# A change to a kernel

A Trainium2 kernel in Tile for eight cores. Each change is traced through the code before it is run; then its result is given, and at the end why.

## The inputs

From the reference program:

~~~python
kernel_name = 'mk_adj_resnorm_d1_adj_512_d124f0'
_drawn_inputs = setup_float32
def setup_float32(seed: int = 0):
    np.random.seed(seed)
    _w = jnp.asarray
    def _rec_inputs():
        import jax
        import jax.numpy as jnp
        _gk = jax.random.key(0)
        x = -0.0005963 + 1.001 * jax.random.normal(jax.random.fold_in(_gk, 1), (3327, 512), jnp.float32)
        _w = (1.0 + jnp.arange(3327, dtype=jnp.float32)) ** -0.5
        _w = _w / _w.mean()
        _pij = jnp.clip(0.00480914 * _w[:, None] * _w[None, :], 0.0, 1.0)
        _a = jax.random.uniform(jax.random.fold_in(_gk, 2), (3327, 3327)) < _pij
        _af = _a.astype(jnp.float32)
        adj = _af
        return x, adj
    x, adj = _rec_inputs()
    def _L0_gnn_setup():
        import jax, jax.numpy as jnp
        import numpy as np
        N = 6144
        D_IN = 512
        D_OUT = 512
        DENSITY = 0.005
        key = jax.random.key(0)
        ks = jax.random.split(key, 12)
        x = jax.random.normal(ks[0], (N, D_IN), dtype=jnp.float32)
        adj_a = (jax.random.uniform(ks[1], (N, N)) < DENSITY).astype(jnp.float32)
        adj_b = (jax.random.uniform(ks[2], (N, N)) < DENSITY).astype(jnp.float32)
        W_sa = jax.random.normal(ks[3], (D_IN, D_OUT), dtype=jnp.float32) * (1.414 / np.sqrt(D_IN + D_OUT))
        a_sa = jax.random.normal(ks[4], (1, 2 * D_OUT), dtype=jnp.float32) * (1.414 / np.sqrt(1 + 2 * D_OUT))
        stdv = 1.0 / np.sqrt(D_OUT)
        W_gcnb = jax.random.uniform(ks[5], (D_IN, D_OUT), minval=-stdv, maxval=stdv, dtype=jnp.float32)
        b_gcnb = jax.random.uniform(ks[6], (D_OUT,), minval=-stdv, maxval=stdv, dtype=jnp.float32)
        s = 1.0 / np.sqrt(2 * D_IN)
        Wa = jax.random.uniform(ks[7], (1, 2 * D_IN), minval=-s, maxval=s, dtype=jnp.float32)
        ba = jax.random.uniform(ks[8], (1,), minval=-s, maxval=s, dtype=jnp.float32)
        Wb = jax.random.uniform(ks[9], (1, 2 * D_IN), minval=-s, maxval=s, dtype=jnp.float32)
        bb = jax.random.uniform(ks[10], (1,), minval=-s, maxval=s, dtype=jnp.float32)
        return {'x': x, 'adj_a': adj_a, 'adj_b': adj_b, 'W_sa': W_sa, 'a_sa': a_sa, 'W_gcnb': W_gcnb, 'b_gcnb': b_gcnb, 'Wa': Wa, 'ba': ba, 'Wb': Wb, 'bb': bb}
    _L0_gnn_all = _L0_gnn_setup()
    _L0_gnn_in = {k: v for k, v in _L0_gnn_all.items() if k in ('W_sa', 'a_sa', 'W_gcnb', 'b_gcnb', 'Wa', 'ba', 'Wb', 'bb', )}
    del _L0_gnn_all
    return {
        "x": x,
        "adj": adj,
        "L0_gnn_W_sa": _L0_gnn_in["W_sa"],
        "L0_gnn_a_sa": _L0_gnn_in["a_sa"],
        "L0_gnn_W_gcnb": _L0_gnn_in["W_gcnb"],
        "L0_gnn_b_gcnb": _L0_gnn_in["b_gcnb"],
        "L0_gnn_Wa": _L0_gnn_in["Wa"],
        "L0_gnn_ba": _L0_gnn_in["ba"],
        "L0_gnn_Wb": _L0_gnn_in["Wb"],
        "L0_gnn_bb": _L0_gnn_in["bb"],
    }
def setup_float32(seed=0):
    import zlib
    import numpy as np
    out = dict(_drawn_inputs(seed))
    spreads = {}
    factors = {'L0_gnn_a_sa': 3.283, 'L0_gnn_b_gcnb': 21.63, 'L0_gnn_Wa': 3.196}
    for name, (base, spread) in spreads.items():
        noise = np.random.default_rng([zlib.crc32(name.encode()), seed]).standard_normal(out[name].shape)
        drawn = base * np.exp(spread * noise) if base else spread * noise
        out[name] = jnp.asarray(drawn.astype(out[name].dtype))
    for name, factor in factors.items():
        out[name] = (out[name] * factor).astype(out[name].dtype)
    return out
def setup_inputs():
    return {k: jnp.asarray(v).astype(jnp.bfloat16) for k, v in setup_float32(0).items()}
~~~

## The kernel

This version passes the check below.

~~~python
from contextlib import ExitStack
from concourse import bass, mybir
from concourse.expressions import smax, smin
N = 3327
D = 512
NB = 26
RI = 416
JG = 832
TILES = [(0, 128), (128, 128), (256, 96), (352, 64)]
XCH = [(0, 4), (4, 8), (8, 14), (14, 20), (20, 26)]
ACH = [(0, 8), (8, 16), (16, 26)]
F32 = mybir.dt.float32
BF = mybir.dt.bfloat16
I16 = mybir.dt.int16
AF = mybir.ActivationFunctionType
OP = mybir.AluOpType
ET = mybir.EngineType
def input_shard_spec():
    return {}
def kernel(tc, ins, outs):
    with ExitStack() as es:
        body(tc, ins, outs, es)
def body(tc, ins, outs, es):
    nc = tc.nc
    x, adj = ins["x"], ins["adj"]
    wsa, asa = ins["L0_gnn_W_sa"], ins["L0_gnn_a_sa"]
    wg, bg = ins["L0_gnn_W_gcnb"], ins["L0_gnn_b_gcnb"]
    Wa, ba, Wb, bb = ins["L0_gnn_Wa"], ins["L0_gnn_ba"], ins["L0_gnn_Wb"], ins["L0_gnn_bb"]
    out = outs[0]
    def jbase(a):
        return JG * a - (1 if a >= 1 else 0)
    big = es.enter_context(tc.sbuf_pool(name="big", bufs=1))
    wk = es.enter_context(tc.sbuf_pool(name="wk", bufs=2))
    sm = es.enter_context(tc.sbuf_pool(name="sm", bufs=1))
    ps_misc = es.enter_context(tc.psum_pool(name="ps_misc", bufs=1))
    ps_st = es.enter_context(tc.psum_pool(name="ps_st", bufs=2))
    ps_acc = es.enter_context(tc.psum_pool(name="ps_acc", bufs=1))
    es.enter_context(tc.manual_schedule(engines={ET.PE, ET.DVE, ET.Activation, ET.Pool, ET.SP}))
    xs = big.tile([128, NB, D], BF, name="xs")
    adjn = big.tile([128, 13, JG], BF, name="adjn")
    at = big.tile([128, NB, RI], BF, name="at")
    ex = big.tile([128, NB, RI], BF, name="ex")
    ws = big.tile([128, 4, D], BF, name="ws")
    wgs = big.tile([128, 4, D], BF, name="wgs")
    bg_b = sm.tile([128, D], BF, name="bg_b")
    arow = sm.tile([8, 128], BF, name="arow")
    wrow = sm.tile([16, 128], BF, name="wrow")
    gbias = sm.tile([128, 2], BF, name="gbias")
    ident_f = sm.tile([128, 128], F32, name="ident_f")
    ident = sm.tile([128, 128], BF, name="ident")
    ones_f = sm.tile([128, 1], F32, name="ones_f")
    acc = sm.tile([128, 2, RI], F32, name="acc")
    nc.gpsimd.memset(ident_f[:], 1.0)
    nc.gpsimd.affine_select(out=ident_f[:], in_=ident_f[:], compare_op=OP.is_equal, fill=0.0,
                            base=0, pattern=[[-1, 128]], channel_multiplier=1)
    nc.vector.tensor_copy(ident[:], ident_f[:])
    mhalf = sm.tile([128, 1], F32, name="mhalf")
    nc.gpsimd.memset(ones_f[:], 1.0)
    nc.gpsimd.memset(mhalf[:], -0.5)
    nc.scalar.dma_start(out=ws[:], in_=wsa[:, :].rearrange("(t p) o -> p t o", p=128))
    nc.scalar.dma_start(out=arow[:, :], in_=asa[0, :].rearrange("(t p) -> t p", p=128))
    nc.scalar.preload_act_table(AF.Exp)
    def load_x(eng, c):
        b0, b1 = XCH[c]
        for a in range(4):
            r0 = jbase(a) + 32 * b0
            eng.dma_start(
                out=xs[32 * a:32 * a + 32, b0:b1, :],
                in_=x[r0:r0 + 32 * (b1 - b0), :].rearrange("(b c) d -> c b d", c=32))
    def load_adj(eng, c):
        b0, b1 = ACH[c]
        for a in range(4):
            c0 = jbase(a) + 32 * b0
            eng.dma_start(
                out=adjn[32 * a:32 * a + 32, :, 32 * b0:32 * b1],
                in_=adj[bass.ds(st, RI), c0:c0 + 32 * (b1 - b0)].rearrange("(g r) c -> r g c", r=32))
    pid = nc.sync.partition_id()
    st = nc.sync.snap(smax(smin(pid * RI - smin(pid >> 1, 1), 7 * RI - 1), 0), min_val=0, max_val=7 * RI - 1)
    xo = []
    for t, (i0, n) in enumerate(TILES):
        xt = sm.tile([128, D], BF, name=f"xo{t}")
        nc.sync.dma_start(out=xt[:n, :], in_=x[bass.ds(st + i0, n), :])
        xo.append(xt)
    load_adj(nc.sync, 0)
    load_x(nc.sync, 0)
    load_x(nc.sync, 1)
    load_adj(nc.sync, 1)
    load_x(nc.sync, 2)
    load_adj(nc.sync, 2)
    load_x(nc.sync, 3)
    load_x(nc.sync, 4)
    nc.sync.dma_start(out=wgs[:], in_=wg[:, :].rearrange("(t p) o -> p t o", p=128))
    nc.sync.dma_start(out=wrow[0:8, :], in_=Wa[0, :].rearrange("(t p) -> t p", p=128))
    nc.sync.dma_start(out=wrow[8:16, :], in_=Wb[0, :].rearrange("(t p) -> t p", p=128))
    nc.sync.dma_start(out=gbias[:, 0:1], in_=ba[None, :].partition_broadcast(128))
    nc.sync.dma_start(out=gbias[:, 1:2], in_=bb[None, :].partition_broadcast(128))
    nc.sync.dma_start(out=bg_b[:], in_=bg[None, :].partition_broadcast(128))
    pwm = ps_misc.tile([128, 128], F32, name="pm")
    for _ in range(36):
        nc.tensor.matmul(pwm[:, :], ident[:, :], ident[:, :], start=True, stop=True)
    av = sm.tile([128, 8], BF, name="av")
    aw = sm.tile([128, 16], BF, name="aw")
    wtt = sm.tile([128, 4, D], BF, name="wtt")
    xT = sm.tile([128, 4, RI], BF, name="xT")
    pw = ps_misc.tile([128, 1024], BF, name="pm")
    nc.tensor.transpose(pw[:, :8], arow[:, :], ident[:8, :8])
    nc.scalar.copy(av[:], pw[:, :8])
    for q in range(2):
        pq = ps_st.tile([128, 2, D], BF, name="pst")
        for k in range(2):
            for dt in range(4):
                ot = 2 * q + k
                nc.tensor.transpose(pq[:, k, 128 * dt:128 * dt + 128], ws[:, dt, 128 * ot:128 * ot + 128], ident[:, :])
        if q == 0:
            nc.scalar.copy(wtt[:, 0:2, :], pq[:])
        else:
            nc.vector.tensor_copy(wtt[:, 2:4, :], pq[:])
    for h in range(2):
        pt = ps_acc.tile([128, 2, D], BF, name=f"psA{h}")
        for k in range(2):
            dt = 2 * h + k
            for t, (i0, n) in enumerate(TILES):
                nc.tensor.transpose(pt[:, k, i0:i0 + n], xo[t][:n, 128 * dt:128 * dt + 128], ident[:n, :n])
        if h == 0:
            nc.scalar.copy(xT[:, 0:2, :], pt[:, :, :RI])
        else:
            nc.vector.tensor_copy(xT[:, 2:4, :], pt[:, :, :RI])
    pv = ps_misc.tile([128, 4, 2], F32, name="pm")
    for dt in range(4):
        for ot in range(4):
            nc.tensor.matmul(pv[:, dt, :], wtt[:, ot, 128 * dt:128 * dt + 128], av[:, ot:ot + 5:4],
                             start=(ot == 0), stop=(ot == 3))
    vhl = sm.tile([128, 4, 2, 2], BF, name="vhl")
    nc.vector.tensor_copy(vhl[:, :, :, 0], pv[:])
    nc.vector.tensor_tensor(vhl[:, :, :, 1], pv[:], vhl[:, :, :, 0], OP.subtract)
    psA = [ps_acc.tile([128, D], F32, name=f"psA{dt}") for dt in range(4)]
    def mm_a(b, dt):
        nc.tensor.matmul(psA[dt][:, :RI], xs[:, b, 128 * dt:128 * dt + 128], at[:, b, :],
                         start=(b == 0), stop=(b == NB - 1))
    def mm_a4(b):
        for dt in range(4):
            mm_a(b, dt)
    def transpose_adj(b):
        nc.vector.transpose(
            at[:, b:b + 2, :].rearrange("p b (g r) -> p g b r", r=32),
            adjn[:, :, 32 * b:32 * b + 64].rearrange("p g (b r) -> p g b r", r=32))
    psr = ps_misc.tile([32, 13, 2], F32, name="pm")
    for q in range(13):
        for dt in range(4):
            nc.tensor.matmul(psr[:, q, :], xT[:, dt, 32 * q:32 * q + 32], vhl[:, dt, 1, :],
                             start=(dt == 0), stop=(dt == 3))
    srm = sm.tile([32, 13], F32, name="srm")
    srh = sm.tile([32, 13], F32, name="srh")
    nc.vector.memset(adjn[32:64, :, 0:1], 0.0)
    transpose_adj(0)
    nc.vector.tensor_copy(srh[:], psr[:, :, 0])
    nc.vector.tensor_tensor(srm[:], srh[:], psr[:, :, 1], OP.add)
    srg = sm.tile([32, 8, 13], F32, name="srg")
    with tc.collective(replica_groups=[list(range(8))], shared_outs=[srg[:]], sems=1) as cc:
        (recv,) = cc.sems
        inc = cc.remote_dma_broadcast_einops(srg[:], srm[:], remote_sem=recv, repeat="R p f -> S p R f")
        cc.wait_inc(recv, inc, acquire=[srg[:]])
    for b in range(2, 12, 2):
        transpose_adj(b)
    psl = ps_misc.tile([128, D], F32, name="pm")
    for k in range(8):
        nc.tensor.matmul(psl[:, :RI], vhl[:, k // 2, 0, k % 2:k % 2 + 1].to_broadcast([128, 128]), xT[:, k // 2, :],
                         start=(k == 0), stop=(k == 7))
    slb = sm.tile([128, RI], F32, name="slb")
    nc.scalar.mul(slb[:], psl[:, :RI], 0.99)
    for b in range(12):
        mm_a4(b)
    sr = sm.tile([128, NB], F32, name="sr")
    sr01 = sm.tile([128, NB], F32, name="sr01")
    sr99 = sm.tile([128, NB], F32, name="sr99")
    srm01 = sm.tile([128, NB], F32, name="srm01")
    for a in range(4):
        nc.scalar.copy(sr[32 * a:32 * a + 32, :].rearrange("p (h f) -> p h f", h=2), srg[:, 2 * a:2 * a + 2, :])
    nc.vector.tensor_scalar(sr99[:], sr[:], 0.99, None, OP.mult)
    nc.vector.tensor_scalar(sr01[:], sr[:], 0.01, None, OP.mult)
    nc.vector.tensor_scalar(srm01[:], sr[:], -0.01, None, OP.mult)
    y2 = sm.tile([128, 4, RI], BF, name="y2")
    half = sm.tile([128, 2], F32, name="half")
    gates, bts, eps = [], [], []
    def make_e(b0):
        tmp = wk.tile([128, 2, RI], F32, name="tmp")
        mk = wk.tile([128, 2, RI], I16, name="mk")
        b = b0 + 1
        nc.vector.tensor_scalar(tmp[:, 0, :], slb[:], sr[:, b0:b0 + 1], sr01[:, b0:b0 + 1], OP.add, OP.max)
        nc.scalar.activation(tmp[:, 1, :], slb[:], AF.Relu, bias=sr99[:, b:b + 1], scale=1.0)
        nc.scalar.activation(ex[:, b0, :], tmp[:, 0, :], AF.Exp, scale=-1.0)
        nc.scalar.activation(ex[:, b, :], tmp[:, 1, :], AF.Exp, bias=srm01[:, b:b + 1], scale=-1.0)
        nc.vector.tensor_scalar(mk[:], at[:, b0:b0 + 2, :], 0.0, -1.0, OP.not_equal, OP.mult)
        return mk
    def mask_e(b0, mk):
        e16 = ex[:, b0:b0 + 2, :].bitcast(I16)
        nc.vector.tensor_tensor(e16, e16, mk[:], OP.bitwise_and)
        if b0 == 0:
            nc.gpsimd.tensor_copy(acc[:], ex[:, b0:b0 + 2, :])
        else:
            nc.gpsimd.tensor_tensor(acc[:], acc[:], ex[:, b0:b0 + 2, :], OP.add)
    def mm_e(pe, b, i0, n):
        for dt in range(4):
            nc.tensor.matmul(pe[:, dt, :], xs[:, b, 128 * dt:128 * dt + 128], ex[:, b, i0:i0 + n],
                             start=(b == 0 and dt == 0), stop=(b == NB - 1), skip_group_check=True)
    pes = [ps_acc.tile([128, 4, TILES[0][1]], F32, name="psE")]
    def stage_b_pe(t, pgall):
        i0, n = TILES[t]
        pb = ps_st.tile([128, D], F32, name="pst")
        for dt in range(4):
            nc.tensor.matmul(pb[:n, :], y2[:, dt, i0:i0 + n], wgs[:, dt, :], start=(dt == 0), stop=(dt == 3))
        pg = pgall[:, t, :]
        for dt in range(4):
            nc.tensor.matmul(pg[:n, 2:3], xT[:, dt, i0:i0 + n], vhl[:, dt, 0, 0:1], start=(dt == 0), stop=(dt == 3))
        for dt in range(4):
            nc.tensor.matmul(pg[:n, 0:2], xT[:, dt, i0:i0 + n], aw[:, 4 + dt:13 + dt:8], start=(dt == 0), stop=False)
        for dt in range(4):
            nc.tensor.matmul(pg[:n, 0:2], y2[:, dt, i0:i0 + n], aw[:, dt:9 + dt:8], start=False, stop=(dt == 3))
        return pb, pg
    def stage_b_post(t, pb, pg):
        i0, n = TILES[t]
        g = sm.tile([128, 2], F32, name=f"g{t}")
        for q in range(2):
            nc.scalar.activation(g[:n, q:q + 1], pg[:n, q:q + 1], AF.Tanh, bias=half[:n, q:q + 1], scale=0.5)
        nc.vector.tensor_scalar(g[:n, :], g[:n, :], 0.5, 0.5, OP.mult, OP.add)
        ep = sm.tile([128, 1], F32, name=f"ep{t}")
        nc.scalar.activation(ep[:n, :], pg[:n, 2:3], AF.Exp, scale=0.01)
        bt = sm.tile([128, D], F32, name=f"bt{t}")
        nc.scalar.activation(bt[:n, :], pb[:n, :], AF.Copy, scale=g[:n, 1:2])
        nc.vector.scalar_tensor_tensor(bt[:n, :], bg_b[:n, :], g[:n, 1:2], bt[:n, :], OP.mult, OP.add)
        eps.append(ep)
        gates.append(g)
        bts.append(bt)
    prev = None
    sb = {}
    for k in range(13):
        mk = make_e(2 * k)
        if k < 7:
            transpose_adj(12 + 2 * k)
            if k < 5:
                mm_a4(12 + 2 * k)
                mm_a4(13 + 2 * k)
            if k == 6:
                for dt in range(4):
                    for b in range(NB - 4, NB):
                        mm_a(b, dt)
                paw = ps_misc.tile([128, 16], BF, name="pm")
                nc.tensor.transpose(paw[:, :], wrow[:, :], ident[:16, :16])
        if prev is not None:
            mask_e(*prev)
        prev = (2 * k, mk)
        if k >= 2:
            for b in (2 * k - 4, 2 * k - 3):
                mm_e(pes[0], b, *TILES[0])
    mask_e(*prev)
    nc.scalar.copy(y2[:, 0, :], psA[0][:, :RI])
    nc.vector.tensor_copy(y2[:, 1, :], psA[1][:, :RI])
    nc.scalar.copy(y2[:, 2, :], psA[2][:, :RI])
    nc.vector.tensor_copy(y2[:, 3, :], psA[3][:, :RI])
    nc.scalar.copy(aw[:], paw[:])
    nc.vector.tensor_scalar(half[:], gbias[:], 0.5, None, OP.mult)
    for b in range(22, 26):
        mm_e(pes[0], b, *TILES[0])
    pgall = ps_acc.tile([128, 4, 4], F32, name="psA0")
    everys = [sm.tile([n, 8, D], BF, name=f"every{t}") for t, (i0, n) in enumerate(TILES)]
    cc = es.enter_context(tc.collective(replica_groups=[list(range(8))], shared_outs=[e[:] for e in everys], sems=4))
    sas = [sm.tile([128, 1], F32, name=f"sa{t}") for t in range(4)]
    def row_scales():
        pd = ps_misc.tile([128, 4], F32, name="pm")
        for t, (i0, n) in enumerate(TILES):
            for k in range(2):
                nc.tensor.matmul(pd[:n, t:t + 1], acc[:, k, i0:i0 + n], ones_f[:, 0:1], start=(k == 0), stop=(k == 1))
        for t, (i0, n) in enumerate(TILES):
            nc.vector.tensor_scalar(sas[t][:n, :], eps[t][:n, :], 1e-5, pd[:n, t:t + 1], OP.mult, OP.add)
        for t, (i0, n) in enumerate(TILES):
            nc.vector.reciprocal(sas[t][:n, :], sas[t][:n, :])
        for t, (i0, n) in enumerate(TILES):
            nc.vector.tensor_tensor(sas[t][:n, :], sas[t][:n, :], gates[t][:n, 0:1], OP.mult)
    def stage_a(t, pe):
        i0, n = TILES[t]
        last = t == 3
        y1a = wk.tile([128, 2, 128], BF, name="y1a")
        y1b = wk.tile([128, 2, 128], BF, name="y1b")
        nc.scalar.copy(y1a[:, :, :n], pe[:, 0:2, :])
        (nc.scalar.copy if last else nc.vector.tensor_copy)(y1b[:, :, :n], pe[:, 2:4, :])
        y1 = [y1a[:, 0, :n], y1a[:, 1, :n], y1b[:, 0, :n], y1b[:, 1, :n]]
        nh = 2 if last else 1
        w = D // nh
        cols = [slice(w * h, w * h + w) for h in range(nh)]
        pz = ps_st.tile([128, D], F32, name="pst")
        z = wk.tile([128, D], F32, name="z")
        y = wk.tile([128, D], F32, name="y")
        stt = sm.tile([128, nh, 6], F32, name=f"st{t}")
        for c in cols:
            for dt in range(4):
                nc.tensor.matmul(pz[:n, c], y1[dt], ws[:, dt, c], start=(dt == 0), stop=(dt == 3))
        for c in cols:
            nc.vector.scalar_tensor_tensor(z[:n, c], pz[:n, c], sas[t][:n, :], bts[t][:n, c], OP.mult, OP.add)
            nc.scalar.activation(z[:n, c], z[:n, c], AF.Tanh, scale=0.5)
        for c in cols:
            nc.vector.scalar_tensor_tensor(y[:n, c], z[:n, c], 0.5, xo[t][:n, c], OP.mult, OP.add)
        for h, c in enumerate(cols):
            nc.vector.bn_stats(stt[:n, h, :], y[:n, c])
        mv = sm.tile([128, 2], F32, name=f"mv{t}")
        nc.vector.bn_aggr(mv[:n, :], stt[:n, :, :])
        rs = sm.tile([128, 1], F32, name=f"rs{t}")
        nc.vector.tensor_scalar(rs[:n, :], mv[:n, 1:2], 1e-5, None, OP.add)
        nc.gpsimd.tensor_tensor(rs[:n, :], rs[:n, :], mhalf[:n, :], OP.pow)
        res = sm.tile([n, D], BF, name=f"res{t}")
        nc.vector.tensor_scalar(res[:, :], y[:n, :], mv[:n, 0:1], rs[:n, :], OP.subtract, OP.mult)
        every = everys[t]
        inc = cc.remote_dma_broadcast_einops(every[:], res[:], remote_sem=cc.sems[t], repeat="R p f -> S p R f")
        cc.wait_inc(cc.sems[t], inc, acquire=[every[:]])
        nc.sync.dma_start(out=out[i0:i0 + n, :], in_=every[:, 0, :])
        nc.sync.dma_start(out=out[RI:2 * RI, :][i0:i0 + n, :], in_=every[:, 1, :])
        nc.sync.dma_start(out=out[2 * RI - 1:N, :].rearrange("(r q) d -> q r d", r=6)[i0:i0 + n],
                          in_=every[:, 2:8, :])
    pe = pes[0]
    for t, (i0, n) in enumerate(TILES):
        if t == 0:
            continue
        prev_pe = pe
        pe = ps_acc.tile([128, 4, n], F32, name=f"psA{t}")
        for b in range(NB):
            mm_e(pe, b, i0, n)
            if t == 1 and b in (1, 4, 7, 10):
                u = (b - 1) // 3
                pbg = stage_b_pe(u, pgall)
                stage_b_post(u, *pbg)
            if t == 1 and b == 14:
                row_scales()
            if b == (15 if t == 1 else 5):
                stage_a(t - 1, prev_pe)
    stage_a(3, pe)
~~~

## The check

Each version is built for the chip and then run in the instruction-level simulator with its race detector on. The run must end, and the outputs must be finite and agree with the reference within bounds. A version can fail by a data race, a semaphore race, a deadlock, NaN or inf, wrong values, a read of memory that it has not written, or a refusal by the build. The simulator fills memory that was never written with NaN and refuses most reads of bytes that still belong to an earlier tile. Tile gives a tile its slot at its first write; tiles of one tag take their slots in the order in which the code first writes them, while other ready work may be reordered; a deadlock over slots is found when the kernel is built.

## Change 1, to the kernel above

~~~diff
--- before.py
+++ after.py
@@ -1,6 +1,8 @@
 from contextlib import ExitStack
 from concourse import bass, mybir
 from concourse.expressions import smax, smin
+from concourse.libnrt import PhysicalAddress, logical_to_physical_core_id
+from concourse.replica_groups import get_dma_mask_from_physical
 N = 3327
 D = 512
 NB = 26
@@ -262,8 +264,9 @@
     for b in range(22, 26):
         mm_e(pes[0], b, *TILES[0])
     pgall = ps_acc.tile([128, 4, 4], F32, name="psA0")
-    everys = [sm.tile([n, 8, D], BF, name=f"every{t}") for t, (i0, n) in enumerate(TILES)]
+    everys = [sm.tile([n, 7, D], BF, name=f"every{t}") for t, (i0, n) in enumerate(TILES)]
     cc = es.enter_context(tc.collective(replica_groups=[list(range(8))], shared_outs=[e[:] for e in everys], sems=4))
+    ress = []
     sas = [sm.tile([128, 1], F32, name=f"sa{t}") for t in range(4)]
     def row_scales():
         pd = ps_misc.tile([128, 4], F32, name="pm")
@@ -308,13 +311,7 @@
         nc.gpsimd.tensor_tensor(rs[:n, :], rs[:n, :], mhalf[:n, :], OP.pow)
         res = sm.tile([n, D], BF, name=f"res{t}")
         nc.vector.tensor_scalar(res[:, :], y[:n, :], mv[:n, 0:1], rs[:n, :], OP.subtract, OP.mult)
-        every = everys[t]
-        inc = cc.remote_dma_broadcast_einops(every[:], res[:], remote_sem=cc.sems[t], repeat="R p f -> S p R f")
-        cc.wait_inc(cc.sems[t], inc, acquire=[every[:]])
-        nc.sync.dma_start(out=out[i0:i0 + n, :], in_=every[:, 0, :])
-        nc.sync.dma_start(out=out[RI:2 * RI, :][i0:i0 + n, :], in_=every[:, 1, :])
-        nc.sync.dma_start(out=out[2 * RI - 1:N, :].rearrange("(r q) d -> q r d", r=6)[i0:i0 + n],
-                          in_=every[:, 2:8, :])
+        ress.append(res)
     pe = pes[0]
     for t, (i0, n) in enumerate(TILES):
         if t == 0:
@@ -332,3 +329,21 @@
             if b == (15 if t == 1 else 5):
                 stage_a(t - 1, prev_pe)
     stage_a(3, pe)
+    for arm in tc.SwitchCoreId([ET.Pool]):
+        rank = arm.logical % 8
+        phys = [logical_to_physical_core_id(arm.logical - rank + r, arm.node_id_4) for r in range(8)]
+        masks = [get_dma_mask_from_physical(phys[r], phys[0]) for r in range(8)]
+        root = PhysicalAddress.from_phys(phys[0], node_id=arm.node_id_4)
+        if rank == 0:
+            cc.wait_entry_barrier(synchronizes=[e[:] for e in everys])
+            for t in range(4):
+                cc.wait_inc(cc.sems[t], sum(m.bit_count() for m in masks[1:]), acquire=[everys[t][:]])
+        else:
+            for t in range(4):
+                cc.remote_dma(everys[t][:, rank - 1, :], ress[t][:], remote_sem=cc.sems[t],
+                              pid=root.pnc, routing_id=root.rid, dma_engine_mask=masks[rank])
+    for t, (i0, n) in enumerate(TILES):
+        nc.sync.dma_start(out=out[i0:i0 + n, :], in_=ress[t][:])
+        nc.sync.dma_start(out=out[RI:2 * RI, :][i0:i0 + n, :], in_=everys[t][:, 0, :])
+        nc.sync.dma_start(out=out[2 * RI - 1:N, :].rearrange("(r q) d -> q r d", r=6)[i0:i0 + n],
+                          in_=everys[t][:, 1:7, :])
~~~

### Trace

1. The diff, in order.
 - Imports: `PhysicalAddress`, `logical_to_physical_core_id`, `get_dma_mask_from_physical`; no memory is touched.
 - `everys[t]` shrinks from `[n, 8, D]` to `[n, 7, D]`; still tags `every0..3` in `sm`, still in `shared_outs`, with four semaphores. A list `ress` appears.
 - `stage_a` loses the broadcast, `cc.wait_inc` and three output DMAs; it keeps `res{t}` in `ress`.
 - After `stage_a(3, pe)`, `tc.SwitchCoreId([ET.Pool])` gives one Pool arm per core: rank 0 waits, ranks 1 to 7 send one slice per tile.
 - A common tail on SP writes `out` from `ress[t]`, `everys[t][:, 0, :]` and `everys[t][:, 1:7, :]`.

2. Space and lifetime. Each `every` row falls from 8·512·2 = 8192 bytes to 7168 bytes per partition, so four tiles save 4096 bytes. `res0..res3` are four separate tags with one slot each, first written for t = 0, 1, 2, 3. Does holding all four to the end force a slot to wait? No: no later tile uses any of those tags, so no slot cycle forms.

3. Order of `ress`. `stage_a(t - 1, prev_pe)` runs in trips t = 1, 2, 3 and appends res0, res1, res2; the last call appends res3. The list has four entries before the Switch. Shapes are `[128,512]`, `[128,512]`, `[96,512]`, `[64,512]`, each fully written by `nc.vector.tensor_scalar(res[:, :], ...)`.

4. Row mapping on rank 0. `st` is 0 for rank 0, 416 for rank 1, 831 for rank 2 and 2911 for rank 7.
 - Rank 0's `ress[t]` goes to `out[i0:i0+n]`, rows 0 to 415 over the four tiles.
 - Slot 0 comes from rank 1 and goes to 416 + i0.
 - Slots 1 to 6 come from ranks 2 to 7. The destination starts at 831, splits into r=6 blocks of q=416, and ends at 831 + 2496 = 3327.
 - For t = 3, r = 5, the last row is 831 + 2080 + 352 + 63 = 3326.
 Row 831 is written by slot 0's last row (416 + 415) and by slot 1's first row. Is that an unordered double write? The old tail had the same overlap, on the same tensor from the same engine; Tile records write-after-write dependencies and generates the semaphores, so the two DMAs are ordered. Both carry the same graph row.

5. Semaphore values at the root. For tile t, ranks 1 to 7 each issue one `remote_dma` with `remote_sem=cc.sems[t]` and `dma_engine_mask=masks[rank]`. The root waits for `sum(m.bit_count() for m in masks[1:])`. The same function of the same pair `(phys[r], phys[0])` yields the mask on both sides, so if each selected engine posts one increment, the total is met only when all seven have landed. The Trainium skill says that each participating engine's last descriptor is a strongly ordered increment behind that engine's data, and that only the full count means all data landed. With a distinct semaphore per tile, a send of t = 1 cannot fill the count of t = 0. The full-count wait needs every contribution, so ranks arriving in any order are harmless.

6. Entry of the collective. Can a peer write the root's `everys` before the root is ready? The root arm calls `cc.wait_entry_barrier(synchronizes=...)`; the sender arms print no such call. The ready signals belong to the collective, and its peers wait for them; how `remote_dma` consumes them is not printed. The bytes at the root have no earlier writer under those tags, so the printed lines show no overlap. This remains unseen rather than a finding.

7. Operands and dependencies at the sender. `ress[t][:]` is SBUF bf16 `[n, 512]`; the destination slice `everys[t][:, rank - 1, :]` is `[n, 512]` with rank − 1 from 0 to 6, inside 7 slots. Shapes agree. DVE writes `res`, and the Pool send carries that dependency through Tile. SP's later DMA only reads `res`, as the send does, so the two reads cannot conflict. Pool's earlier work, `rs` pow and the `acc` adds, precedes the arm without needing anything from it, so no wait cycle forms there.

8. Removed waits. `cc.wait_inc(..., acquire=[every[:]])` formerly ran on every core. Now it runs in the rank 0 arm only, on Pool. Does SP on rank 0 read after it? The acquire names `everys[t]` as written there, so the SP reads depend on the Pool block. On the root the sources are complete.

9. The same tail on ranks 1 to 7. The loop `for t, (i0, n) in enumerate(TILES)` stands outside the arms, so every core runs it. Who writes `everys[t]` on rank 3?
 - Rank 3's own arm writes `everys[t][:, 2, :]`, but with `pid=root.pnc`, so the bytes land on the root.
 - Every other rank also addresses the root.
 - - No memset or local DMA writes `everys`.
 So rank 3's local tiles are never written. The first tail trip reads `everys[0][:, 0, :]`, 128 × 512 elements, and then slots 1 to 6. The same holds for t = 1, 2 and 3. Tile sees a written tile at trace time, so the build has no evident cause to object; the local bytes are still the simulator's NaN fill.

10. Could that stay without effect? Only if the other cores' `out` and their reads were ignored. Nothing printed says that only core 0's result is taken; `input_shard_spec` returns `{}`, and before the change every core produced the full `out`. Rank 3 also puts its own rows at `out[0:416]`, which belong to rank 0, so its output is wrong as well as unfilled.

11. Weighing. The root's data path closes: slots, rows and counts agree. The entry barrier is unseen on the senders. The fault that holds on every schedule is the SP read of unwritten `everys` on ranks 1 to 7. Its NaN would reach their `out`, but the read comes first. The forecast is failure by a read of never-written memory, with real doubt because the check may look only at core 0.

Verdict before the run: it reads memory that it has not written, or goes out of bounds (chance of passing: 45 in 100).

### Result

The version read memory that it had not written, or went out of bounds.

~~~text
concourse.bass_interp.WorkerFailure: Worker process crashed during simulation: 4 (exit code 1), 7 (exit code 1)
Worker 4 raised RuntimeError: Attempt to read data for sbuf tensor every0_729 (id: 66) accessed memory that's uninitialized
(The other workers' errors are in this exception's `raised`, and on stderr.)
~~~

## Trying a fix

Step 9 found this: every0_729, read by workers 4 and 7, is everys[0], the source of the tail's first remote-slot read on cores that receive nothing. The output DMAs must belong to the rank 0 arm, with SP in the Switch; filling the senders' tiles would only store false rows.

~~~diff
--- before.py
+++ after.py
@@ -330,5 +330,5 @@
                 stage_a(t - 1, prev_pe)
     stage_a(3, pe)
-    for arm in tc.SwitchCoreId([ET.Pool]):
+    for arm in tc.SwitchCoreId([ET.Pool, ET.SP]):
         rank = arm.logical % 8
         phys = [logical_to_physical_core_id(arm.logical - rank + r, arm.node_id_4) for r in range(8)]
@@ -339,11 +339,11 @@
             for t in range(4):
                 cc.wait_inc(cc.sems[t], sum(m.bit_count() for m in masks[1:]), acquire=[everys[t][:]])
+            for t, (i0, n) in enumerate(TILES):
+                nc.sync.dma_start(out=out[i0:i0 + n, :], in_=ress[t][:])
+                nc.sync.dma_start(out=out[RI:2 * RI, :][i0:i0 + n, :], in_=everys[t][:, 0, :])
+                nc.sync.dma_start(out=out[2 * RI - 1:N, :].rearrange("(r q) d -> q r d", r=6)[i0:i0 + n],
+                                  in_=everys[t][:, 1:7, :])
         else:
             for t in range(4):
                 cc.remote_dma(everys[t][:, rank - 1, :], ress[t][:], remote_sem=cc.sems[t],
                               pid=root.pnc, routing_id=root.rid, dma_engine_mask=masks[rank])
-    for t, (i0, n) in enumerate(TILES):
-        nc.sync.dma_start(out=out[i0:i0 + n, :], in_=ress[t][:])
-        nc.sync.dma_start(out=out[RI:2 * RI, :][i0:i0 + n, :], in_=everys[t][:, 0, :])
-        nc.sync.dma_start(out=out[2 * RI - 1:N, :].rearrange("(r q) d -> q r d", r=6)[i0:i0 + n],
-                          in_=everys[t][:, 1:7, :])
~~~

Only rank 0 now reads everys, and its SP reads wait for the count announced in the same arm, so the message cannot recur. Ranks 1 to 7 leave out unwritten, which passes only if the check takes core 0's result; the printed text does not settle that. The entry barrier of the senders and the increments per mask bit are further unproved points. The chance is somewhat better than even. Chance of passing: 66 in 100.

The patched version passed the check.

The run confirms that no core now meets the unwritten read, and that the copies of `out` on ranks 1 to 7, which nothing writes any more, are not compared; it was not run on a chip. The patch cures the fault and keeps the gather, but gives up a written `out` on those ranks. "read by workers 4 and 7" is a guess for worker 7: the message prints only worker 4's error.

## Why change 1 failed

The rule is that the SBUF bytes a `dma_start` reads must be written on the core that reads them; it comes from the check and the message. Before the change the broadcast filled all eight slots on every core.

The tail held nothing back for data on ranks 1 to 7: `cc.wait_inc` is declared only in rank 0's arm, the join pads the other arms' count, and the SP reads went on. On a chip the read would put stale bytes into copies of `out` that the check does not compare (not run), while rank 0's rows still come from its own `res` tiles and its peers' sends.

The trace in hindsight. Step 9 decided it. Step 8 is false in "formerly ran on every core" and in "Now it runs in the rank 0 arm only, on Pool": the default `cc.wait_inc` executes nothing, and the SP reads wait on the semaphore count itself. The recounted rows, slots and bytes hold. Step 6's entry on the senders and step 9's remark that Tile sees a written tile rested on unprinted lines; the build did accept the tile, and the patched version passes with the senders' arms as they were. Step 10's doubt is settled by the patched version, which passes though ranks 1 to 7 write no row of `out`.

To carry over. When a broadcast becomes a gather to one core, check every read after the per-core arms on the cores that no longer receive: the bytes it reads must still be written in that core's own memory, by the core itself or by a peer's send; otherwise the read must go, or move into the receiving core's arm.
